# Fixed eight-slot image ring with a separate identity ring, and group-wise collection of statistics, in the quantised conv and batch-norm block

A Trainium2 kernel in raw Bass, reviewed for correctness before it was run.

## The reference

~~~python
import numpy as np
import jax
import jax.numpy as jnp
def _softmax(x, axis=-1):
    return jax.nn.softmax(x, axis=axis)
def _gelu(x):
    return jax.nn.gelu(x, approximate=True)
def _silu(x):
    return jax.nn.silu(x)
def _sigmoid(x):
    return jax.nn.sigmoid(x)
def _layernorm(x, axis=-1, eps=1e-5):
    m = jnp.mean(x, axis=axis, keepdims=True)
    v = jnp.var(x, axis=axis, keepdims=True)
    return (x - m) / jnp.sqrt(v + eps)
def _scatter_add(tgt, idx, src, axis=0):
    return tgt.at[idx].add(src)
def _segment_sum(src, seg, n):
    return jax.ops.segment_sum(src, seg, n)
kernel_name = 'mk_conv_seq_d1_conv_nchw128_f72050'
def setup_inputs(seed: int = 0):
    np.random.seed(seed)
    _w = jnp.asarray
    def _rec_inputs():
        import jax
        import jax.numpy as jnp
        _gk = jax.random.key(seed)
        x = -0.0003957 + 1 * jax.random.normal(jax.random.fold_in(_gk, 1), (32, 128, 56, 56), jnp.float32)
        return x
    x = _rec_inputs()
    def _L0_conv_setup():
        import jax, jax.numpy as jnp
        import numpy as np
        WL_W = 8
        WL_A = 8
        EPS = 1e-05
        def _quant_ste(x, bits):
            n = float(2 ** (bits - 1) - 1)
            s = jnp.max(jnp.abs(x)) + 1e-12
            xq = jnp.round(x / s * n) / n * s
            return x + jax.lax.stop_gradient(xq - x)
        def _qconv(x, w):
            xq = _quant_ste(x, WL_A)
            wq = _quant_ste(w, WL_W)
            return jax.lax.conv_general_dilated(xq, wq, window_strides=(1, 1), padding=((1, 1), (1, 1)), dimension_numbers=('NCHW', 'OIHW', 'NCHW'))
        def _bn(x, gamma, beta):
            mean = jnp.mean(x, axis=(0, 2, 3), keepdims=True)
            var = jnp.var(x, axis=(0, 2, 3), keepdims=True)
            xn = (x - mean) * jax.lax.rsqrt(var + EPS)
            return xn * gamma[None, :, None, None] + beta[None, :, None, None]
        key = jax.random.key(seed)
        ks = jax.random.split(key, 3)
        B, C, H, W = (32, 128, 56, 56)
        return {'x': jax.random.normal(ks[0], (B, C, H, W), dtype=jnp.float32), 'w1': jax.random.normal(ks[1], (C, C, 3, 3), dtype=jnp.float32) * 0.05, 'gamma1': jnp.ones((C,), dtype=jnp.float32), 'beta1': jnp.zeros((C,), dtype=jnp.float32), 'w2': jax.random.normal(ks[2], (C, C, 3, 3), dtype=jnp.float32) * 0.05, 'gamma2': jnp.ones((C,), dtype=jnp.float32), 'beta2': jnp.zeros((C,), dtype=jnp.float32)}
    _L0_conv_all = _L0_conv_setup()
    _L0_conv_in = {k: v for k, v in _L0_conv_all.items() if k in ('w1', 'gamma1', 'beta1', 'w2', 'gamma2', 'beta2', )}
    del _L0_conv_all
    return {
        "x": x,
        "L0_conv_w1": _L0_conv_in["w1"],
        "L0_conv_gamma1": _L0_conv_in["gamma1"],
        "L0_conv_beta1": _L0_conv_in["beta1"],
        "L0_conv_w2": _L0_conv_in["w2"],
        "L0_conv_gamma2": _L0_conv_in["gamma2"],
        "L0_conv_beta2": _L0_conv_in["beta2"],
    }
def reference(x, L0_conv_w1, L0_conv_gamma1, L0_conv_beta1, L0_conv_w2, L0_conv_gamma2, L0_conv_beta2):
    import jax
    import jax.numpy as jnp
    def _L0_conv_ref(x, w1, gamma1, beta1, w2, gamma2, beta2):
        import jax, jax.numpy as jnp
        import numpy as np
        WL_W = 8
        WL_A = 8
        EPS = 1e-05
        def _quant_ste(x, bits):
            n = float(2 ** (bits - 1) - 1)
            s = jnp.max(jnp.abs(x)) + 1e-12
            xq = jnp.round(x / s * n) / n * s
            return x + jax.lax.stop_gradient(xq - x)
        def _qconv(x, w):
            xq = _quant_ste(x, WL_A)
            wq = _quant_ste(w, WL_W)
            return jax.lax.conv_general_dilated(xq, wq, window_strides=(1, 1), padding=((1, 1), (1, 1)), dimension_numbers=('NCHW', 'OIHW', 'NCHW'))
        def _bn(x, gamma, beta):
            mean = jnp.mean(x, axis=(0, 2, 3), keepdims=True)
            var = jnp.var(x, axis=(0, 2, 3), keepdims=True)
            xn = (x - mean) * jax.lax.rsqrt(var + EPS)
            return xn * gamma[None, :, None, None] + beta[None, :, None, None]
        identity = x
        out = _qconv(x, w1)
        out = _bn(out, gamma1, beta1)
        out = jax.nn.relu(out)
        out = _qconv(out, w2)
        out = _bn(out, gamma2, beta2)
        out = out + identity
        return jax.nn.relu(out)
    def _gn(v, G=32, eps=1e-5):
        B_, C_, H_, W_ = v.shape
        g = v.reshape(B_, G, C_ // G, H_, W_)
        m = jnp.mean(g, axis=(2, 3, 4), keepdims=True)
        s = jnp.var(g, axis=(2, 3, 4), keepdims=True)
        return ((g - m) / jnp.sqrt(s + eps)).reshape(v.shape)
    def _ln_c(v, eps=1e-6):
        m = jnp.mean(v, axis=1, keepdims=True)
        s = jnp.var(v, axis=1, keepdims=True)
        return (v - m) / jnp.sqrt(s + eps)
    def _ln_t(v, eps=1e-5):
        m = jnp.mean(v, axis=-1, keepdims=True)
        s = jnp.var(v, axis=-1, keepdims=True)
        return (v - m) / jnp.sqrt(s + eps)
    def _to_tokens(v):
        B_, C_, H_, W_ = v.shape
        return v.reshape(B_, C_, H_ * W_).transpose(0, 2, 1)
    def _from_tokens(t, like):
        B_, C_, H_, W_ = like.shape
        return t.transpose(0, 2, 1).reshape(B_, C_, H_, W_)
    x = _L0_conv_ref(x, L0_conv_w1, L0_conv_gamma1, L0_conv_beta1, L0_conv_w2, L0_conv_gamma2, L0_conv_beta2)
    return x
_drawn_inputs = setup_inputs
def setup_inputs(seed=0):
    import zlib
    import numpy as np
    out = dict(_drawn_inputs(seed))
    spreads = {'L0_conv_gamma1': (1.0, 0.2),
     'L0_conv_beta1': (0.0, 0.1),
     'L0_conv_gamma2': (1.0, 0.2),
     'L0_conv_beta2': (0.0, 0.1)}
    factors = {}
    for name, (base, spread) in spreads.items():
        noise = np.random.default_rng([zlib.crc32(name.encode()), seed]).standard_normal(out[name].shape)
        drawn = base * np.exp(spread * noise) if base else spread * noise
        out[name] = jnp.asarray(drawn.astype(out[name].dtype))
    for name, factor in factors.items():
        out[name] = (out[name] * factor).astype(out[name].dtype)
    return out
~~~

## The kernel before

This version passed the check below.

~~~python
from contextlib import ExitStack
import numpy as np
import concourse.bass as bass
from concourse import mybir
ALU = mybir.AluOpType
ACT = mybir.ActivationFunctionType
AX = mybir.AxisListType
F32 = mybir.dt.float32
BF16 = mybir.dt.bfloat16
RMAX = bass.bass_isa.ReduceOp.max
P = 128
LEVELS = 127.0
MAGIC = 12582912.0
TINY = 1e-12
EPS = 1e-5
G = 4
RING = 12
XS = 4
YS = RING - XS
RG = RING // G
ROWS = 8
def conv_bn_block(nc, x, w1, gamma1, beta1, w2, gamma2, beta2, out):
    B, C, H, W = x.shape
    assert C == P and w1.shape == (P, P, 3, 3) and B % 8 == 0 and H % ROWS == 0
    HW = H * W
    CH = H // ROWS
    CN = ROWS * W
    NG = B // G
    TAPS = 9
    HP, WP = H + 2, W + 2
    BD, AD = 6, 2
    GB = (B - RING) // G
    GC = GB + (B - RING) // G
    GD = GC + (B - YS) // G
    KEPT_B = B - RING
    KEPT_C = B - YS
    assert (GD * G) % RING == XS and (GD * G) % B == 0
    YG = YS // G
    x_d = x.rearrange("b c h w -> c b (h w)")
    w1_d, w2_d = (w.rearrange("o c h w -> o (c h w)") for w in (w1, w2))
    out_d = out.rearrange("b c h w -> c b (h w)")
    y1_d = nc.dram_tensor("y1_spill", (P, B, HW), F32, kind="Internal").ap()
    y2_d = nc.dram_tensor("y2_spill", (P, B, HW), F32, kind="Internal").ap()
    with ExitStack() as ctx:
        def sb(name, shape, dt):
            return ctx.enter_context(nc.sbuf_tensor(name, shape, dt))
        def sem(name):
            return ctx.enter_context(nc.semaphore(name))
        ring = sb("ring", [P, RING, HW], F32)
        quant = sb("quant", [P, 2, HP, WP], BF16)
        w_raw = sb("w_raw", [P, 2, P * TAPS], F32)
        w_q = sb("w_q", [P, 2, P * TAPS], BF16)
        w_t = sb("w_t", [P, 2, TAPS, P], BF16)
        ident = sb("ident", [P, P], BF16)
        stats = sb("stats", [P, G, CH, BD], F32)
        moments = sb("moments", [P, B, AD], F32)
        spread = sb("spread", [P, BD], F32)
        total = sb("total", [P, AD], F32)
        x_max = sb("x_max", [P, B], F32)
        y_max = sb("y_max", [P, B], F32)
        par = sb("par", [P, 4], F32)
        magic = sb("magic", [P, 1], F32)
        w_part = sb("w_part", [P, 2], F32)
        x_part = sb("x_part", [P, 1], F32)
        z_part = sb("z_part", [P, 1], F32)
        w_range = sb("w_range", [P, 2], F32)
        x_range = sb("x_range", [P, 1], F32)
        z_range = sb("z_range", [P, 1], F32)
        w_steps = sb("w_steps", [P, 2], F32)
        x_steps = sb("x_steps", [P, 1], F32)
        sink = sb("sink", [P, 1], F32)
        names = ("ge_zero", "sign1", "gamma1_abs", "within", "var", "unit", "var_eps", "root", "r", "rr", "scale1",
                 "shift1", "scale2", "shift2", "offset", "top", "z_steps", "z_scale", "z_bias")
        numbers = sb("numbers", [P, len(names)], F32)
        def v(name):
            k = names.index(name)
            return numbers[:, k:k + 1]
        bank = [ctx.enter_context(nc.psum_tensor(f"bank{c}", [P, 512], F32)) for c in range(CH)]
        loaded = [sem(f"loaded{j}") for j in range(G)]
        x_loaded = [sem(f"x_loaded{j}") for j in range(G)]
        stored = [sem(f"stored{j}") for j in range(G)]
        w_loaded = sem("w_loaded")
        par_loaded = sem("par_loaded")
        ident_zero = sem("ident_zero")
        ident_ready = sem("ident_ready")
        const_ready = sem("const_ready")
        range_found = sem("range_found")
        part_max = sem("part_max")
        all_max = sem("all_max")
        w_rate = sem("w_rate")
        w_scaled = sem("w_scaled")
        w_rounded = sem("w_rounded")
        w_turned = sem("w_turned")
        w_copied = sem("w_copied")
        rate_ready = sem("rate_ready")
        scaled = sem("scaled")
        q_ready = sem("q_ready")
        chunk_ready = sem("chunk_ready")
        evicted = sem("evicted")
        stats_done = sem("stats_done")
        sum_done = sem("sum_done")
        relu_done = sem("relu_done")
        step = sem("step")
        var_ready = sem("var_ready")
        root = sem("root")
        item_counted = sem("item_counted")
        max_found = sem("max_found")
        block = ctx.enter_context(nc.Block())
        def slot(group, j):
            return (group % RG) * G + j
        def image(group, j):
            return (group % NG) * G + j
        def load_target(g_group):
            return (g_group + 1) * 16
        SB = KEPT_B // G
        SC = KEPT_C // G
        @block.sync
        def _(sp):
            def load(src, group, j, first=False):
                if not first:
                    sp.wait_ge(loaded[j], load_target(group - 1))
                sp.dma_start(ring[:, bass.ds(slot(group, j), 1), :],
                             src[:, bass.ds(image(group, j), 1), :]).then_inc(loaded[j], 16)
            def store(dst, group, j):
                return sp.dma_start(dst[:, bass.ds(image(group, j), 1), :],
                                    ring[:, bass.ds(slot(group, j), 1), :]).then_inc(stored[j], 16)
            for group in range(RG):
                for j in range(G):
                    load(x_d, group, j, first=(group == 0))
            with sp.Fori(RG, NG) as i:
                for j in range(G):
                    sp.wait_ge(range_found, (i - RG) * G + j + 1)
                    load(x_d, i, j)
            def spill_and_load(first_group, groups, dst, src, stores_before, evicts_before, stats_before, loads):
                with sp.Fori(0, groups) as i:
                    for j in range(G):
                        pos = i * G + j
                        sp.wait_ge(evicted, evicts_before + (pos + 1) * CH)
                        store(dst, first_group + i, j)
                        sp.wait_ge(item_counted, stats_before + pos + 1)
                        if stats_before == 0:
                            sp.wait_ge(max_found, pos + 1)
                        sp.wait_ge(stored[j], (stores_before + i + 1) * 16)
                        if loads:
                            load(src, first_group + i + RG, j)
            spill_and_load(GB, SB, y1_d, x_d, 0, CH, 0, True)
            nload = NG - RG
            spill_and_load(GC, nload, y2_d, y1_d, SB, CH + B * CH, B, True)
            if SC > nload:
                spill_and_load(GC + nload, SC - nload, y2_d, None, SB + nload,
                               CH + B * CH + nload * G * CH, B + nload * G, False)
            for j in range(G):
                sp.dma_start(ring[:, j, :], x_d[:, j, :]).then_inc(x_loaded[j], 16)
            def next_identity(i, j):
                sp.wait_ge(sum_done, i * G + j + 1)
                sp.wait_ge(x_loaded[j], (i + 1) * 16)
                sp.dma_start(ring[:, bass.ds(j, 1), :],
                             x_d[:, bass.ds((i + 1) * G + j, 1), :]).then_inc(x_loaded[j], 16)
            with sp.Fori(0, NG - YG) as i:
                for j in range(G):
                    next_identity(i, j)
                    sp.wait_ge(stored[j], (SB + SC + i + 1) * 16)
                    sp.wait_ge(loaded[j], load_target(GD + YG - 1 + i))
                    sp.dma_start(ring[:, bass.ds(XS + (i % YG) * G + j, 1), :],
                                 y2_d[:, bass.ds((i + YG) * G + j, 1), :]).then_inc(loaded[j], 16)
            with sp.Fori(NG - YG, NG - 1) as i:
                for j in range(G):
                    next_identity(i, j)
            for j in range(G):
                sp.wait_ge(stored[j], (SB + SC + NG) * 16)
        @block.gpsimd
        def _(pool):
            nc.gpsimd.memset(ident[:], 0.0).then_inc(ident_zero, 1)
            pool.wait_ge(ident_zero, 1)
            nc.gpsimd.affine_select(out=ident[:], in_=ident[:], compare_op=ALU.not_equal, fill=1.0, base=0,
                                    pattern=[[-1, P]], channel_multiplier=1).then_inc(ident_ready, 1)
            pool.wait_ge(part_max, 1)
            nc.gpsimd.partition_all_reduce(w_range[:], w_part[:], P, RMAX).then_inc(all_max, 1)
            pool.wait_ge(part_max, 2)
            nc.gpsimd.partition_all_reduce(x_range[:], x_part[:], P, RMAX).then_inc(all_max, 1)
            pool.wait_ge(part_max, 3)
            nc.gpsimd.partition_all_reduce(z_range[:], z_part[:], P, RMAX).then_inc(all_max, 1)
        @block.tensor
        def _(pe):
            pe.wait_ge(ident_ready, 1)
            for n in range(2):
                pe.wait_ge(w_rounded, n + 1)
                taps = w_q[:, n, :].rearrange("p (c t) -> p t c", t=TAPS)
                for t in range(TAPS):
                    turned = bank[2 * n + t // 8][:].bitcast(BF16)
                    mm = pe.transpose(turned[:, (t % 8) * P:(t % 8 + 1) * P], taps[:, t, :], ident[:])
                mm.then_inc(w_turned, 1)
            def convolve(n):
                with pe.Fori(0, B // 2) as i:
                    for j in range(2):
                        item = n * B + i * 2 + j
                        pe.wait_ge(q_ready, item + 1)
                        for c in range(CH):
                            pe.wait_ge(evicted, item * CH + c + 1)
                            for t in range(TAPS):
                                ky, kx = t // 3, t % 3
                                mm = pe.matmul(bank[c][:, 0:CN], w_t[:, n, t, :],
                                               quant[:, j, c * ROWS + ky:c * ROWS + ky + ROWS, kx:kx + W],
                                               start=(t == 0), stop=(t == TAPS - 1))
                            mm.then_inc(chunk_ready, 1)
            pe.wait_ge(w_copied, 2)
            convolve(0)
            convolve(1)
        @block.scalar
        def _(act):
            act.dma_start(w_raw[:, 0, :], w1_d).then_inc(w_loaded, 16)
            act.dma_start(w_raw[:, 1, :], w2_d).then_inc(w_loaded, 16)
            for k, vec in enumerate((gamma1, beta1, gamma2, beta2)):
                act.dma_start(par[:, k:k + 1], vec.rearrange("(p o) -> p o", o=1)).then_inc(par_loaded, 16)
            act.wait_ge(w_rate, 1)
            for n in range(2):
                nc.scalar.activation(w_raw[:, n, :], w_raw[:, n, :], ACT.Identity, bias=magic[:],
                                     scale=w_steps[:, n:n + 1]).then_inc(w_scaled, 1)
            for n in range(2):
                act.wait_ge(w_turned, n + 1)
                nc.scalar.copy(w_t[:, n, 0:8, :], bank[2 * n][:].bitcast(BF16).rearrange("p (t o) -> p t o", o=P))
                last = nc.scalar.copy(w_t[:, n, 8, :], bank[2 * n + 1][:].bitcast(BF16)[:, 0:P])
                last.then_inc(w_copied, 1)
            act.wait_ge(w_copied, 2)
            nc.scalar.copy(sink[:], magic[:]).then_inc(evicted, CH)
            def scale_item(n, first_group, i, j):
                group = first_group + i
                here = ring[:, bass.ds(slot(group, j), 1), :]
                act.wait_ge(loaded[j], load_target(group))
                if n == 0:
                    op = nc.scalar.activation(here, here, ACT.Identity, bias=magic[:], scale=x_steps[:])
                else:
                    op = nc.scalar.activation(here, here, ACT.Relu, bias=v("z_bias"), scale=v("z_scale"))
                op.then_inc(scaled, 1)
            def copy_chunks(n, first_group, i, j):
                group = first_group + i
                item = n * B + i * G + j
                for c in range(CH):
                    act.wait_ge(chunk_ready, item * CH + c + 1)
                    nc.scalar.copy(ring[:, bass.ds(slot(group, j), 1), c * CN:(c + 1) * CN],
                                   bank[c][:, 0:CN].rearrange("p (o n) -> p o n", o=1)).then_inc(evicted, 1)
            def turn(n, first_group, i, last):
                for j in range(G):
                    if j + 1 < G:
                        scale_item(n, first_group, i, j + 1)
                    elif not last:
                        scale_item(n, first_group, i + 1, 0)
                    copy_chunks(n, first_group, i, j)
            for n, first_group in ((0, GB), (1, GC)):
                act.wait_ge(rate_ready, n + 1)
                scale_item(n, first_group, 0, 0)
                with act.Fori(0, NG - 1) as i:
                    turn(n, first_group, i, False)
                turn(n, first_group, NG - 1, True)
                act.wait_ge(var_ready, n + 1)
                nc.scalar.activation(v("root"), v("var_eps"), ACT.Sqrt).then_inc(root, 1)
            act.wait_ge(rate_ready, 3)
            with act.Fori(0, NG) as i:
                for j in range(G):
                    here = ring[:, bass.ds(XS + (i % YG) * G + j, 1), :]
                    act.wait_ge(sum_done, i * G + j + 1)
                    nc.scalar.activation(here, here, ACT.Relu, bias=v("shift2")).then_inc(relu_done, 1)
                    act.wait_ge(relu_done, i * G + j + 1)
                    act.wait_ge(stored[j], (SB + SC + i) * 16)
                    act.dma_start(out_d[:, bass.ds(i * G + j, 1), :], here).then_inc(stored[j], 16)
        @block.vector
        def _(dve):
            links = [0]
            def link(op):
                links[0] += 1
                op.then_inc(step, 1)
                dve.wait_ge(step, links[0])
            nc.vector.memset(magic[:], MAGIC)
            link(nc.vector.memset(quant[:], 0.0))
            dve.wait_ge(w_loaded, 32)
            nc.vector.tensor_reduce(w_part[:], w_raw[:], AX.X, ALU.max,
                                    apply_absolute_value=True).then_inc(part_max, 1)
            dve.wait_ge(par_loaded, 64)
            link(nc.vector.tensor_scalar(v("ge_zero"), par[:, 0:1], 0.0, None, ALU.is_ge))
            link(nc.vector.tensor_scalar(v("sign1"), v("ge_zero"), 2.0, -1.0, ALU.mult, ALU.add))
            link(nc.vector.tensor_tensor(v("gamma1_abs"), par[:, 0:1], v("sign1"), ALU.mult))
            dve.wait_ge(all_max, 1)
            link(nc.vector.tensor_scalar(w_range[:], w_range[:], TINY, None, ALU.add))
            link(nc.vector.reciprocal(w_steps[:], w_range[:]))
            nc.vector.tensor_scalar(w_steps[:], w_steps[:], LEVELS, None, ALU.mult).then_inc(w_rate, 1)
            def x_ranges(lo, hi):
                with dve.Fori(lo, hi) as i:
                    for j in range(G):
                        dve.wait_ge(loaded[j], load_target(i))
                        nc.vector.tensor_reduce(x_max[:, bass.ds(i * G + j, 1)],
                                                ring[:, bass.ds(slot(i, j), 1), :], AX.X, ALU.max,
                                                apply_absolute_value=True).then_inc(range_found, 1)
            x_ranges(0, 2)
            dve.wait_ge(w_scaled, 1)
            nc.vector.tensor_scalar(w_q[:, 0, :], w_raw[:, 0, :], MAGIC, v("sign1"),
                                    ALU.subtract, ALU.mult).then_inc(w_rounded, 1)
            dve.wait_ge(w_scaled, 2)
            nc.vector.tensor_scalar(w_q[:, 1, :], w_raw[:, 1, :], MAGIC, None,
                                    ALU.subtract).then_inc(w_rounded, 1)
            x_ranges(2, NG)
            dve.wait_ge(range_found, B)
            nc.vector.tensor_reduce(x_part[:], x_max[:], AX.X, ALU.max).then_inc(part_max, 1)
            dve.wait_ge(all_max, 2)
            link(nc.vector.tensor_scalar(x_range[:], x_range[:], TINY, None, ALU.add))
            link(nc.vector.reciprocal(x_steps[:], x_range[:]))
            nc.vector.tensor_scalar(x_steps[:], x_steps[:], LEVELS, None, ALU.mult).then_inc(rate_ready, 1)
            def round_item(n, first_group, i, j, reuse):
                group = first_group + i
                item = n * B + i * G + j
                dve.wait_ge(scaled, item + 1)
                if reuse:
                    dve.wait_ge(chunk_ready, (item - 1) * CH)
                here = ring[:, bass.ds(slot(group, j), 1), :].rearrange("p o (h w) -> p (o h) w", w=W)
                inside = quant[:, j % 2, 1:H + 1, 1:W + 1]
                if n == 0:
                    op = nc.vector.tensor_scalar(inside, here, MAGIC, None, ALU.subtract)
                else:
                    op = nc.vector.tensor_scalar(inside, here, MAGIC, MAGIC, ALU.add, ALU.subtract)
                op.then_inc(q_ready, 1)
            def item_stats(n, first_group, i, j):
                group = first_group + i
                pos = i * G + j
                here = ring[:, bass.ds(slot(group, j), 1), :]
                for c in range(CH):
                    dve.wait_ge(evicted, CH + (n * B + pos) * CH + c + 1)
                    op = nc.vector.bn_stats(stats[:, j, c, :], here[:, :, c * CN:(c + 1) * CN])
                op.then_inc(item_counted, 1)
                if n == 0:
                    nc.vector.tensor_reduce(y_max[:, bass.ds(pos, 1)], here, AX.X, ALU.max).then_inc(max_found, 1)
                dve.wait_ge(item_counted, n * B + pos + 1)
                nc.vector.bn_aggr(moments[:, bass.ds(pos, 1), :],
                                  stats[:, j, :, :].rearrange("p c s -> p (c s)")).then_inc(stats_done, 1)
            def turn(n, first_group, i, last):
                for j in range(G):
                    if j + 1 < G:
                        round_item(n, first_group, i, j + 1, True)
                    elif not last:
                        round_item(n, first_group, i + 1, 0, True)
                    item_stats(n, first_group, i, j)
            def batch_norm(n, gamma, beta, x_rng):
                dve.wait_ge(stats_done, (n + 1) * B)
                link(nc.vector.bn_stats(spread[:], moments[:, :, 0]))
                link(nc.vector.bn_aggr(total[:], spread[:]))
                link(nc.vector.tensor_reduce(v("within"), moments[:, :, 1], AX.X, ALU.add))
                link(nc.vector.scalar_tensor_tensor(v("var"), v("within"), 1.0 / B, total[:, 1:2], ALU.mult, ALU.add))
                link(nc.vector.tensor_scalar(v("unit"), x_rng, 1.0 / LEVELS, None, ALU.mult))
                link(nc.vector.tensor_scalar(v("unit"), v("unit"), w_range[:, n:n + 1], 1.0 / LEVELS,
                                             ALU.mult, ALU.mult))
                link(nc.vector.tensor_scalar(v("var_eps"), v("var"), v("unit"), v("unit"), ALU.mult, ALU.mult))
                op = nc.vector.tensor_scalar(v("var_eps"), v("var_eps"), EPS, None, ALU.add)
                op.then_inc(var_ready, 1)
                dve.wait_ge(root, n + 1)
                link(nc.vector.reciprocal(v("r"), v("root")))
                link(nc.vector.tensor_scalar(v("rr"), v("r"), v("r"), v("var_eps"), ALU.mult, ALU.mult))
                link(nc.vector.tensor_scalar(v("rr"), v("rr"), -0.5, 1.5, ALU.mult, ALU.add))
                link(nc.vector.tensor_scalar(v("r"), v("r"), v("rr"), v("unit"), ALU.mult, ALU.mult))
                link(nc.vector.tensor_tensor(v(f"scale{n + 1}"), v("r"), gamma, ALU.mult))
                link(nc.vector.tensor_tensor(v("offset"), total[:, 0:1], v(f"scale{n + 1}"), ALU.mult))
                link(nc.vector.tensor_tensor(v(f"shift{n + 1}"), beta, v("offset"), ALU.subtract))
            for n, first_group in ((0, GB), (1, GC)):
                dve.wait_ge(rate_ready, n + 1)
                round_item(n, first_group, 0, 0, reuse=(n == 1))
                with dve.Fori(0, NG - 1) as i:
                    turn(n, first_group, i, False)
                turn(n, first_group, NG - 1, True)
                if n == 0:
                    batch_norm(0, v("gamma1_abs"), par[:, 1:2], x_range[:])
                    dve.wait_ge(max_found, B)
                    link(nc.vector.tensor_reduce(v("top"), y_max[:], AX.X, ALU.max))
                    link(nc.vector.tensor_scalar(v("top"), v("top"), v("scale1"), v("shift1"), ALU.mult, ALU.add))
                    nc.vector.tensor_scalar(z_part[:], v("top"), 0.0, None, ALU.max).then_inc(part_max, 1)
                    dve.wait_ge(all_max, 3)
                    link(nc.vector.tensor_scalar(z_range[:], z_range[:], TINY, None, ALU.add))
                    link(nc.vector.reciprocal(v("z_steps"), z_range[:]))
                    link(nc.vector.tensor_scalar(v("z_steps"), v("z_steps"), LEVELS, None, ALU.mult))
                    link(nc.vector.tensor_tensor(v("z_scale"), v("scale1"), v("z_steps"), ALU.mult))
                    nc.vector.tensor_tensor(v("z_bias"), v("shift1"), v("z_steps"), ALU.mult).then_inc(rate_ready, 1)
            batch_norm(1, par[:, 2:3], par[:, 3:4], z_range[:])
            nc.vector.tensor_copy(sink[:], v("shift2")).then_inc(rate_ready, 1)
            with dve.Fori(0, NG) as i:
                for j in range(G):
                    here = ring[:, bass.ds(XS + (i % YG) * G + j, 1), :]
                    dve.wait_ge(loaded[j], load_target(GD + i))
                    dve.wait_ge(x_loaded[j], (i + 1) * 16)
                    nc.vector.scalar_tensor_tensor(here, here, v("scale2"), ring[:, bass.ds(j, 1), :],
                                                   ALU.mult, ALU.add).then_inc(sum_done, 1)
def kernel(**inputs):
    import concourse.bacc as bacc
    from concourse.bass_utils import run_bass_kernel_spmd
    names = ["x", "L0_conv_w1", "L0_conv_gamma1", "L0_conv_beta1", "L0_conv_w2", "L0_conv_gamma2", "L0_conv_beta2"]
    nc = bacc.Bacc("TRN2", target_bir_lowering=False, num_devices=1)
    arrays, args = {}, []
    for name in names:
        a = np.ascontiguousarray(inputs[name])
        arrays[f"in_{name}"] = a
        args.append(nc.dram_tensor(f"in_{name}", a.shape, mybir.dt.from_np(a.dtype), kind="ExternalInput").ap())
    shape = arrays["in_x"].shape
    args.append(nc.dram_tensor("out_0", shape, F32, kind="ExternalOutput").ap())
    conv_bn_block(nc, *args)
    result = run_bass_kernel_spmd(nc, [arrays], core_ids=[0])
    return result.results[0]["out_0"]
~~~

## The change

The change replaces the twelve-slot ring, whose slot was computed at run time, with eight slots addressed statically as `ring[:, j, :]`. A four-slot `x_ring` is added for the identity input of the last pass. Per-image maxima and moments first go to small fixed tiles, `x_found` and `found`, and are copied once per group into `x_max` and `moments`. The aim is to remove register-addressed operands from most compute instructions, and to drop waits that the single-buffered group order already implies.

~~~diff
--- before.py
+++ after.py
@@ -12,13 +12,10 @@
 LEVELS = 127.0
 MAGIC = 12582912.0
 TINY = 1e-12
 EPS = 1e-5
-G = 4
-RING = 12
+G = 8
 XS = 4
-YS = RING - XS
-RG = RING // G
 ROWS = 8
 def conv_bn_block(nc, x, w1, gamma1, beta1, w2, gamma2, beta2, out):
     B, C, H, W = x.shape
     assert C == P and w1.shape == (P, P, 3, 3) and B % 8 == 0 and H % ROWS == 0
@@ -28,15 +25,10 @@
     NG = B // G
     TAPS = 9
     HP, WP = H + 2, W + 2
     BD, AD = 6, 2
-    GB = (B - RING) // G
-    GC = GB + (B - RING) // G
-    GD = GC + (B - YS) // G
-    KEPT_B = B - RING
-    KEPT_C = B - YS
-    assert (GD * G) % RING == XS and (GD * G) % B == 0
-    YG = YS // G
+    KEPT = NG - 1
+    GA, GB, GC, GD = 0, KEPT, 2 * KEPT, 3 * KEPT
     x_d = x.rearrange("b c h w -> c b (h w)")
     w1_d, w2_d = (w.rearrange("o c h w -> o (c h w)") for w in (w1, w2))
     out_d = out.rearrange("b c h w -> c b (h w)")
     y1_d = nc.dram_tensor("y1_spill", (P, B, HW), F32, kind="Internal").ap()
@@ -45,20 +37,22 @@
         def sb(name, shape, dt):
             return ctx.enter_context(nc.sbuf_tensor(name, shape, dt))
         def sem(name):
             return ctx.enter_context(nc.semaphore(name))
-        ring = sb("ring", [P, RING, HW], F32)
+        ring = sb("ring", [P, G, HW], F32)
+        x_ring = sb("x_ring", [P, XS, HW], F32)
         quant = sb("quant", [P, 2, HP, WP], BF16)
         w_raw = sb("w_raw", [P, 2, P * TAPS], F32)
         w_q = sb("w_q", [P, 2, P * TAPS], BF16)
         w_t = sb("w_t", [P, 2, TAPS, P], BF16)
         ident = sb("ident", [P, P], BF16)
         stats = sb("stats", [P, G, CH, BD], F32)
-        moments = sb("moments", [P, B, AD], F32)
+        found = sb("found", [P, G, AD + 1], F32)
+        moments = sb("moments", [P, B, AD + 1], F32)
         spread = sb("spread", [P, BD], F32)
         total = sb("total", [P, AD], F32)
+        x_found = sb("x_found", [P, G], F32)
         x_max = sb("x_max", [P, B], F32)
-        y_max = sb("y_max", [P, B], F32)
         par = sb("par", [P, 4], F32)
         magic = sb("magic", [P, 1], F32)
         w_part = sb("w_part", [P, 2], F32)
         x_part = sb("x_part", [P, 1], F32)
@@ -76,9 +70,9 @@
             k = names.index(name)
             return numbers[:, k:k + 1]
         bank = [ctx.enter_context(nc.psum_tensor(f"bank{c}", [P, 512], F32)) for c in range(CH)]
         loaded = [sem(f"loaded{j}") for j in range(G)]
-        x_loaded = [sem(f"x_loaded{j}") for j in range(G)]
+        x_loaded = [sem(f"x_loaded{j}") for j in range(XS)]
         stored = [sem(f"stored{j}") for j in range(G)]
         w_loaded = sem("w_loaded")
         par_loaded = sem("par_loaded")
         ident_zero = sem("ident_zero")
@@ -96,79 +90,67 @@
         scaled = sem("scaled")
         q_ready = sem("q_ready")
         chunk_ready = sem("chunk_ready")
         evicted = sem("evicted")
-        stats_done = sem("stats_done")
         sum_done = sem("sum_done")
         relu_done = sem("relu_done")
         step = sem("step")
         var_ready = sem("var_ready")
         root = sem("root")
+        aggregated = sem("aggregated")
         item_counted = sem("item_counted")
+        kept = sem("kept")
         max_found = sem("max_found")
         block = ctx.enter_context(nc.Block())
-        def slot(group, j):
-            return (group % RG) * G + j
-        def image(group, j):
-            return (group % NG) * G + j
-        def load_target(g_group):
-            return (g_group + 1) * 16
-        SB = KEPT_B // G
-        SC = KEPT_C // G
+        def first_image(group):
+            return (group % NG) * G
+        def load_target(group):
+            return (group + 1) * 16
         @block.sync
         def _(sp):
-            def load(src, group, j, first=False):
-                if not first:
-                    sp.wait_ge(loaded[j], load_target(group - 1))
-                sp.dma_start(ring[:, bass.ds(slot(group, j), 1), :],
-                             src[:, bass.ds(image(group, j), 1), :]).then_inc(loaded[j], 16)
-            def store(dst, group, j):
-                return sp.dma_start(dst[:, bass.ds(image(group, j), 1), :],
-                                    ring[:, bass.ds(slot(group, j), 1), :]).then_inc(stored[j], 16)
-            for group in range(RG):
-                for j in range(G):
-                    load(x_d, group, j, first=(group == 0))
-            with sp.Fori(RG, NG) as i:
-                for j in range(G):
-                    sp.wait_ge(range_found, (i - RG) * G + j + 1)
+            def load(src, group, j):
+                sp.dma_start(ring[:, j:j + 1, :],
+                             src[:, bass.ds(first_image(group) + j, 1), :]).then_inc(loaded[j], 16)
+            for j in range(G):
+                load(x_d, 0, j)
+            with sp.Fori(1, NG) as i:
+                for j in range(G):
+                    sp.wait_ge(range_found, (i - 1) * G + j + 1)
                     load(x_d, i, j)
-            def spill_and_load(first_group, groups, dst, src, stores_before, evicts_before, stats_before, loads):
-                with sp.Fori(0, groups) as i:
+            def spill_and_load(n, first_group, dst, src):
+                with sp.Fori(0, KEPT) as i:
                     for j in range(G):
-                        pos = i * G + j
-                        sp.wait_ge(evicted, evicts_before + (pos + 1) * CH)
-                        store(dst, first_group + i, j)
-                        sp.wait_ge(item_counted, stats_before + pos + 1)
-                        if stats_before == 0:
-                            sp.wait_ge(max_found, pos + 1)
-                        sp.wait_ge(stored[j], (stores_before + i + 1) * 16)
-                        if loads:
-                            load(src, first_group + i + RG, j)
-            spill_and_load(GB, SB, y1_d, x_d, 0, CH, 0, True)
-            nload = NG - RG
-            spill_and_load(GC, nload, y2_d, y1_d, SB, CH + B * CH, B, True)
-            if SC > nload:
-                spill_and_load(GC + nload, SC - nload, y2_d, None, SB + nload,
-                               CH + B * CH + nload * G * CH, B + nload * G, False)
-            for j in range(G):
-                sp.dma_start(ring[:, j, :], x_d[:, j, :]).then_inc(x_loaded[j], 16)
+                        item = n * B + i * G + j
+                        sp.wait_ge(evicted, CH + (item + 1) * CH)
+                        sp.dma_start(dst[:, bass.ds(first_image(first_group + i) + j, 1), :],
+                                     ring[:, j:j + 1, :]).then_inc(stored[j], 16)
+                        sp.wait_ge(item_counted, item + 1)
+                        if n == 0:
+                            sp.wait_ge(max_found, item + 1)
+                        sp.wait_ge(stored[j], (n * KEPT + i + 1) * 16)
+                        load(src, first_group + i + 1, j)
+            spill_and_load(0, GB, y1_d, x_d)
+            spill_and_load(1, GC, y2_d, y1_d)
+            def identity(i, j, k):
+                sp.dma_start(x_ring[:, k:k + 1, :],
+                             x_d[:, bass.ds(first_image(GD + i) + j, 1), :]).then_inc(x_loaded[k], 16)
             def next_identity(i, j):
                 sp.wait_ge(sum_done, i * G + j + 1)
-                sp.wait_ge(x_loaded[j], (i + 1) * 16)
-                sp.dma_start(ring[:, bass.ds(j, 1), :],
-                             x_d[:, bass.ds((i + 1) * G + j, 1), :]).then_inc(x_loaded[j], 16)
-            with sp.Fori(0, NG - YG) as i:
+                if j < G - XS:
+                    identity(i, j + XS, j)
+                else:
+                    identity(i + 1, j + XS - G, j - (G - XS))
+            for j in range(XS):
+                identity(0, j, j)
+            with sp.Fori(0, NG - 1) as i:
                 for j in range(G):
                     next_identity(i, j)
-                    sp.wait_ge(stored[j], (SB + SC + i + 1) * 16)
-                    sp.wait_ge(loaded[j], load_target(GD + YG - 1 + i))
-                    sp.dma_start(ring[:, bass.ds(XS + (i % YG) * G + j, 1), :],
-                                 y2_d[:, bass.ds((i + YG) * G + j, 1), :]).then_inc(loaded[j], 16)
-            with sp.Fori(NG - YG, NG - 1) as i:
-                for j in range(G):
-                    next_identity(i, j)
+                    sp.wait_ge(stored[j], (2 * KEPT + i + 1) * 16)
+                    load(y2_d, GD + i + 1, j)
+            for j in range(G - XS):
+                next_identity(NG - 1, j)
             for j in range(G):
-                sp.wait_ge(stored[j], (SB + SC + NG) * 16)
+                sp.wait_ge(stored[j], (2 * KEPT + NG) * 16)
         @block.gpsimd
         def _(pool):
             nc.gpsimd.memset(ident[:], 0.0).then_inc(ident_zero, 1)
             pool.wait_ge(ident_zero, 1)
@@ -222,48 +204,42 @@
                 last = nc.scalar.copy(w_t[:, n, 8, :], bank[2 * n + 1][:].bitcast(BF16)[:, 0:P])
                 last.then_inc(w_copied, 1)
             act.wait_ge(w_copied, 2)
             nc.scalar.copy(sink[:], magic[:]).then_inc(evicted, CH)
-            def scale_item(n, first_group, i, j):
-                group = first_group + i
-                here = ring[:, bass.ds(slot(group, j), 1), :]
+            def scale_item(n, group, j):
+                here = ring[:, j, :]
                 act.wait_ge(loaded[j], load_target(group))
                 if n == 0:
                     op = nc.scalar.activation(here, here, ACT.Identity, bias=magic[:], scale=x_steps[:])
                 else:
                     op = nc.scalar.activation(here, here, ACT.Relu, bias=v("z_bias"), scale=v("z_scale"))
                 op.then_inc(scaled, 1)
-            def copy_chunks(n, first_group, i, j):
-                group = first_group + i
-                item = n * B + i * G + j
-                for c in range(CH):
-                    act.wait_ge(chunk_ready, item * CH + c + 1)
-                    nc.scalar.copy(ring[:, bass.ds(slot(group, j), 1), c * CN:(c + 1) * CN],
-                                   bank[c][:, 0:CN].rearrange("p (o n) -> p o n", o=1)).then_inc(evicted, 1)
             def turn(n, first_group, i, last):
                 for j in range(G):
                     if j + 1 < G:
-                        scale_item(n, first_group, i, j + 1)
+                        scale_item(n, first_group + i, j + 1)
                     elif not last:
-                        scale_item(n, first_group, i + 1, 0)
-                    copy_chunks(n, first_group, i, j)
+                        scale_item(n, first_group + i + 1, 0)
+                    item = n * B + i * G + j
+                    for c in range(CH):
+                        act.wait_ge(chunk_ready, item * CH + c + 1)
+                        nc.scalar.copy(ring[:, j, c * CN:(c + 1) * CN], bank[c][:, 0:CN]).then_inc(evicted, 1)
             for n, first_group in ((0, GB), (1, GC)):
                 act.wait_ge(rate_ready, n + 1)
-                scale_item(n, first_group, 0, 0)
+                scale_item(n, first_group, 0)
                 with act.Fori(0, NG - 1) as i:
                     turn(n, first_group, i, False)
                 turn(n, first_group, NG - 1, True)
                 act.wait_ge(var_ready, n + 1)
                 nc.scalar.activation(v("root"), v("var_eps"), ACT.Sqrt).then_inc(root, 1)
             act.wait_ge(rate_ready, 3)
             with act.Fori(0, NG) as i:
                 for j in range(G):
-                    here = ring[:, bass.ds(XS + (i % YG) * G + j, 1), :]
+                    here = ring[:, j:j + 1, :]
                     act.wait_ge(sum_done, i * G + j + 1)
                     nc.scalar.activation(here, here, ACT.Relu, bias=v("shift2")).then_inc(relu_done, 1)
                     act.wait_ge(relu_done, i * G + j + 1)
-                    act.wait_ge(stored[j], (SB + SC + i) * 16)
-                    act.dma_start(out_d[:, bass.ds(i * G + j, 1), :], here).then_inc(stored[j], 16)
+                    act.dma_start(out_d[:, bass.ds(first_image(GD + i) + j, 1), :], here).then_inc(stored[j], 16)
         @block.vector
         def _(dve):
             links = [0]
             def link(op):
@@ -286,60 +262,69 @@
             def x_ranges(lo, hi):
                 with dve.Fori(lo, hi) as i:
                     for j in range(G):
                         dve.wait_ge(loaded[j], load_target(i))
-                        nc.vector.tensor_reduce(x_max[:, bass.ds(i * G + j, 1)],
-                                                ring[:, bass.ds(slot(i, j), 1), :], AX.X, ALU.max,
+                        nc.vector.tensor_reduce(x_found[:, j:j + 1], ring[:, j, :], AX.X, ALU.max,
                                                 apply_absolute_value=True).then_inc(range_found, 1)
-            x_ranges(0, 2)
+                    dve.wait_ge(range_found, (i + 1) * G)
+                    nc.vector.tensor_copy(x_max[:, bass.ds(i * G, G)], x_found[:]).then_inc(kept, 1)
+            x_ranges(0, 1)
             dve.wait_ge(w_scaled, 1)
             nc.vector.tensor_scalar(w_q[:, 0, :], w_raw[:, 0, :], MAGIC, v("sign1"),
                                     ALU.subtract, ALU.mult).then_inc(w_rounded, 1)
             dve.wait_ge(w_scaled, 2)
             nc.vector.tensor_scalar(w_q[:, 1, :], w_raw[:, 1, :], MAGIC, None,
                                     ALU.subtract).then_inc(w_rounded, 1)
-            x_ranges(2, NG)
-            dve.wait_ge(range_found, B)
+            x_ranges(1, NG)
+            dve.wait_ge(kept, NG)
             nc.vector.tensor_reduce(x_part[:], x_max[:], AX.X, ALU.max).then_inc(part_max, 1)
             dve.wait_ge(all_max, 2)
             link(nc.vector.tensor_scalar(x_range[:], x_range[:], TINY, None, ALU.add))
             link(nc.vector.reciprocal(x_steps[:], x_range[:]))
             nc.vector.tensor_scalar(x_steps[:], x_steps[:], LEVELS, None, ALU.mult).then_inc(rate_ready, 1)
-            def round_item(n, first_group, i, j, reuse):
-                group = first_group + i
-                item = n * B + i * G + j
+            def round_item(n, item, j, reuse=True):
                 dve.wait_ge(scaled, item + 1)
                 if reuse:
                     dve.wait_ge(chunk_ready, (item - 1) * CH)
-                here = ring[:, bass.ds(slot(group, j), 1), :].rearrange("p o (h w) -> p (o h) w", w=W)
+                here = ring[:, j, :].rearrange("p (h w) -> p h w", w=W)
                 inside = quant[:, j % 2, 1:H + 1, 1:W + 1]
                 if n == 0:
                     op = nc.vector.tensor_scalar(inside, here, MAGIC, None, ALU.subtract)
                 else:
                     op = nc.vector.tensor_scalar(inside, here, MAGIC, MAGIC, ALU.add, ALU.subtract)
                 op.then_inc(q_ready, 1)
-            def item_stats(n, first_group, i, j):
-                group = first_group + i
-                pos = i * G + j
-                here = ring[:, bass.ds(slot(group, j), 1), :]
-                for c in range(CH):
-                    dve.wait_ge(evicted, CH + (n * B + pos) * CH + c + 1)
-                    op = nc.vector.bn_stats(stats[:, j, c, :], here[:, :, c * CN:(c + 1) * CN])
-                op.then_inc(item_counted, 1)
+            def aggregate(j):
+                nc.vector.bn_aggr(found[:, j, 0:AD],
+                                  stats[:, j, :, :].rearrange("p c s -> p (c s)")).then_inc(aggregated, 1)
+            def keep(n, i, lo, hi):
+                nc.vector.tensor_copy(moments[:, bass.ds(i * G + lo, hi - lo), :],
+                                      found[:, lo:hi, :]).then_inc(kept, 1)
+            def turn(n, i, last):
+                for j in range(G):
+                    item = n * B + i * G + j
+                    if j > 0:
+                        dve.wait_ge(item_counted, item)
+                    if j + 1 < G or not last:
+                        round_item(n, item + 1, (j + 1) % G)
+                    if j > 0:
+                        aggregate(j - 1)
+                    for c in range(CH):
+                        dve.wait_ge(evicted, CH + item * CH + c + 1)
+                        op = nc.vector.bn_stats(stats[:, j, c, :], ring[:, j, c * CN:(c + 1) * CN])
+                    op.then_inc(item_counted, 1)
+                    if n == 0:
+                        nc.vector.tensor_reduce(found[:, j, AD:AD + 1], ring[:, j, :], AX.X,
+                                                ALU.max).then_inc(max_found, 1)
+                dve.wait_ge(item_counted, n * B + (i + 1) * G)
                 if n == 0:
-                    nc.vector.tensor_reduce(y_max[:, bass.ds(pos, 1)], here, AX.X, ALU.max).then_inc(max_found, 1)
-                dve.wait_ge(item_counted, n * B + pos + 1)
-                nc.vector.bn_aggr(moments[:, bass.ds(pos, 1), :],
-                                  stats[:, j, :, :].rearrange("p c s -> p (c s)")).then_inc(stats_done, 1)
-            def turn(n, first_group, i, last):
-                for j in range(G):
-                    if j + 1 < G:
-                        round_item(n, first_group, i, j + 1, True)
-                    elif not last:
-                        round_item(n, first_group, i + 1, 0, True)
-                    item_stats(n, first_group, i, j)
+                    dve.wait_ge(max_found, (i + 1) * G)
+                dve.wait_ge(aggregated, n * B + (i + 1) * G - 1)
+                keep(n, i, 0, G - 1)
+                aggregate(G - 1)
+                dve.wait_ge(aggregated, n * B + (i + 1) * G)
+                keep(n, i, G - 1, G)
             def batch_norm(n, gamma, beta, x_rng):
-                dve.wait_ge(stats_done, (n + 1) * B)
+                dve.wait_ge(kept, NG + (n + 1) * 2 * NG)
                 link(nc.vector.bn_stats(spread[:], moments[:, :, 0]))
                 link(nc.vector.bn_aggr(total[:], spread[:]))
                 link(nc.vector.tensor_reduce(v("within"), moments[:, :, 1], AX.X, ALU.add))
                 link(nc.vector.scalar_tensor_tensor(v("var"), v("within"), 1.0 / B, total[:, 1:2], ALU.mult, ALU.add))
@@ -356,18 +341,17 @@
                 link(nc.vector.tensor_scalar(v("r"), v("r"), v("rr"), v("unit"), ALU.mult, ALU.mult))
                 link(nc.vector.tensor_tensor(v(f"scale{n + 1}"), v("r"), gamma, ALU.mult))
                 link(nc.vector.tensor_tensor(v("offset"), total[:, 0:1], v(f"scale{n + 1}"), ALU.mult))
                 link(nc.vector.tensor_tensor(v(f"shift{n + 1}"), beta, v("offset"), ALU.subtract))
-            for n, first_group in ((0, GB), (1, GC)):
+            for n in range(2):
                 dve.wait_ge(rate_ready, n + 1)
-                round_item(n, first_group, 0, 0, reuse=(n == 1))
+                round_item(n, n * B, 0, reuse=(n == 1))
                 with dve.Fori(0, NG - 1) as i:
-                    turn(n, first_group, i, False)
-                turn(n, first_group, NG - 1, True)
+                    turn(n, i, False)
+                turn(n, NG - 1, True)
                 if n == 0:
                     batch_norm(0, v("gamma1_abs"), par[:, 1:2], x_range[:])
-                    dve.wait_ge(max_found, B)
-                    link(nc.vector.tensor_reduce(v("top"), y_max[:], AX.X, ALU.max))
+                    link(nc.vector.tensor_reduce(v("top"), moments[:, :, AD], AX.X, ALU.max))
                     link(nc.vector.tensor_scalar(v("top"), v("top"), v("scale1"), v("shift1"), ALU.mult, ALU.add))
                     nc.vector.tensor_scalar(z_part[:], v("top"), 0.0, None, ALU.max).then_inc(part_max, 1)
                     dve.wait_ge(all_max, 3)
                     link(nc.vector.tensor_scalar(z_range[:], z_range[:], TINY, None, ALU.add))
@@ -378,12 +362,12 @@
             batch_norm(1, par[:, 2:3], par[:, 3:4], z_range[:])
             nc.vector.tensor_copy(sink[:], v("shift2")).then_inc(rate_ready, 1)
             with dve.Fori(0, NG) as i:
                 for j in range(G):
-                    here = ring[:, bass.ds(XS + (i % YG) * G + j, 1), :]
+                    here = ring[:, j, :]
                     dve.wait_ge(loaded[j], load_target(GD + i))
-                    dve.wait_ge(x_loaded[j], (i + 1) * 16)
-                    nc.vector.scalar_tensor_tensor(here, here, v("scale2"), ring[:, bass.ds(j, 1), :],
+                    dve.wait_ge(x_loaded[j % XS], (i * (G // XS) + j // XS + 1) * 16)
+                    nc.vector.scalar_tensor_tensor(here, here, v("scale2"), x_ring[:, j % XS, :],
                                                    ALU.mult, ALU.add).then_inc(sum_done, 1)
 def kernel(**inputs):
     import concourse.bacc as bacc
     from concourse.bass_utils import run_bass_kernel_spmd
~~~

## The check

The check is the build for the chip, then a run in the instruction-level simulator with its race detector on. The run must end, and the outputs must be finite and agree with the reference within bounds. The ways it can end:

A. it passes
B. a data race: two accesses to the same memory (SBUF, PSUM or DRAM) that nothing orders, a PSUM bank conflict among them
C. a semaphore race: a wait that different increments can meet, or an increment or clear that is not ordered with a wait and can change what the wait sees
D. deadlock or hang: instructions wait on each other for ever, whether the build finds the cycle, the simulator stops, or the run times out
E. NaN or inf turns up in an output or on the way
F. wrong values: finite, but they differ from the reference by more than the check allows
G. a read of memory that was never written or still holds another tile's data, or an access out of bounds
H. the build refuses the kernel: no space, an operand or instruction that the hardware rules do not allow, or a check of the builder such as low-precision accumulation
I. the chip stops the program with an error

## The review, before the run

With B=32, G=8 and CH=7 the constants are NG=4, KEPT=3, GB=3, GC=6, GD=9.

**Group order.**
- Pass A loads groups 0–3.
- Conv 1 handles groups 3–6, images 24, 0, 8, 16. It spills 3–5 and keeps images 16–23 in the ring.
- Conv 2 handles groups 6–9 and reloads y1 for images 24, 0, 8, exactly the spilled ones. It spills y2 for 16, 24, 0 and keeps 8–15.
- The last pass handles groups 9–12: images 8–15 in place, then 16, 24, 0. `first_image(GD + i)` agrees for y2, x and out.

**`loaded[j]`.** The explicit wait before each load is gone, so a chain must replace it.
- Pass A: `range_found` follows the Vector wait on the previous load.
- Convs: `evicted` follows ACT's wait on `loaded[j]`.
- Last pass: `sum_done` follows the Vector wait.
- One load per semaphore is in flight. The final value is 13·16, the target of group 12.

**`stored[j]`.** There are 3+3 spills and 4 outputs, and the last wait is `(2 * KEPT + NG) * 16` = 160. ACT no longer waits on `stored[j]` before its output DMA. SP waits for that store before `load(y2_d, GD + i + 1, j)`, and the next store depends on that load.

**`x_loaded[k]`.** Item (i, j) is load number 2i + j//4 + 1 on k = j%4, which matches the Vector wait. SP overwrites `x_ring[k]` only after `sum_done` of the item four earlier. The tail loop issues the last four identities.

**Ring reuse in the convs.** SP waits for `evicted`, its own store, `item_counted`, and for n=0 `max_found`, before reloading. ACT's `scale_item` for the next group's slot 0 needs only item 0 of the current group to be finished, so there is no cycle.

**`quant` and banks.** G is even, so j%2 equals item parity. `round_item` for item+1 waits for `chunk_ready` at item·CH. The PE waits on `evicted` are unchanged.

**Vector counts.**
- `aggregated` is n·32+(i+1)·8−1 before the first `keep` and one more before the second.
- `kept` gives 4 from the ranges and 8 per conv, so `batch_norm` waits for 12 and 20.
- `aggregate(j - 1)` comes after the wait on `item_counted` for that item.

**`found` reuse.** The wait on `aggregated` after `aggregate(G - 1)` also shows that the seven-slot copy has finished before the next turn writes slot 0. Slot 7 is rewritten only after later `item_counted` waits. In conv 2 column AD holds finite old maxima.

**Space, shapes and numerics.** The two rings total 150,528 bytes per partition, as before. The whole is about 185 KB, below the roughly 208 KiB that the Trainium skill's SBUF page calls usable. `[P,7,3]`, `[P,8]` and `[P,448]` operands match. Arithmetic is unchanged, and the top value now comes from `moments[:, :, AD]`. More distinct wait expressions per loop body is a small build risk.

**Least trusted place: `x_ranges`.** `tensor_copy(x_max[:, bass.ds(i * G, G)], x_found[:])` reads all eight columns. The next trip's `tensor_reduce(x_found[:, j:j + 1], ...)` rewrites them after only a wait on `loaded[j]`.
- That load was released by `range_found`, before the copy, so no semaphore orders the copy's read before the new write. `kept` is awaited only after the last trip.
- What remains is program order on one in-order engine. The Trainium skill's VectorE page reports stale data for a same-engine read after write. This is a write after read: the copy has consumed its inputs before the reduce can deliver a result over 3136 elements.
- The read after write here is guarded by `dve.wait_ge(range_found, (i + 1) * G)`.
- If the detector demands a completed wait for anti-dependences on one engine too, this is the first report. Values would be right either way.

A pass is the more likely result, with that one reservation.

A 0.58, B 0.29, C 0.03, D 0.03, E 0.01, F 0.02, G 0.01, H 0.02, I 0.01

Forecast: A

## The result

The version failed with a data race.

~~~text
RaceCondition: Single-core race (core 0)
WRITE(x_found) without proper synchronization with prior op READ(x_found) which is DVE instruction #18, but this WRITE is only synchronized with DVE instructions through #17.
Prior Instruction I-2170 : DVE TensorCopy wait:S[range_found]>=8 out=[dt.float32@x_max_set:[[32, 128], [1, 8]]] in=[dt.float32@x_found_set:[[8, 128], [1, 8]]]  update:S[kept]++1
Current Instruction I-2187 : DVE TensorReduce wait:S[loaded0]>=R[DVE_tmp_2184] out=[dt.float32@x_found_set:[[8, 128], [1, 1]]] in=[dt.float32@ring_set:[[25088, 128], [1, 3136]]] op=AluOpType.max axis=AxisListType.X apply_absolute_value=True  update:S[range_found]++1
~~~

## The repair

A later version passed the same check. Against the failing version:

~~~diff
--- before.py
+++ after.py
@@ -267,6 +267,7 @@
                                                 apply_absolute_value=True).then_inc(range_found, 1)
                     dve.wait_ge(range_found, (i + 1) * G)
                     nc.vector.tensor_copy(x_max[:, bass.ds(i * G, G)], x_found[:]).then_inc(kept, 1)
+                    dve.wait_ge(kept, i + 1)
             x_ranges(0, 1)
             dve.wait_ge(w_scaled, 1)
             nc.vector.tensor_scalar(w_q[:, 0, :], w_raw[:, 0, :], MAGIC, v("sign1"),
@@ -322,6 +323,7 @@
                 aggregate(G - 1)
                 dve.wait_ge(aggregated, n * B + (i + 1) * G)
                 keep(n, i, G - 1, G)
+                dve.wait_ge(kept, NG + 2 * (n * NG + i + 1))
             def batch_norm(n, gamma, beta, x_rng):
                 dve.wait_ge(kept, NG + (n + 1) * 2 * NG)
                 link(nc.vector.bn_stats(spread[:], moments[:, :, 0]))
~~~

## Which parts matter

Each of these was run through the same check:

- only the part of the repair at lines 270 to 270 (from `x_ranges(0, 1)`) of the failing version: passed the check
- only the part of the repair at lines 325 to 325 (from `def batch_norm(n, gamma, beta, x_rng):`) of the failing version: failed with a data race, as before

## Why

**The fault.** `x_found` is one eight-column staging tile that is filled again for every group. Inside `x_ranges` the Vector engine runs these lines:

- `nc.vector.tensor_reduce(x_found[:, j:j + 1], ring[:, j, :], AX.X, ALU.max, ...)` writes column j, eight times.
- `dve.wait_ge(range_found, (i + 1) * G)` waits for those eight writes.
- `nc.vector.tensor_copy(x_max[:, bass.ds(i * G, G)], x_found[:]).then_inc(kept, 1)` reads all eight columns.

The next group's reduce then writes column 0 after waiting only on `loaded[j]`. The copy signals completion on `kept`. Nothing waits on `kept` until `dve.wait_ge(kept, NG)`, after the last trip.

The wait on `loaded[j]` cannot stand in for it. SP issues that load after `range_found` reaches `(i - 1) * G + j + 1`, which a reduce increments before the copy is issued.

The version before had no such reuse. Each reduce wrote its own column of `x_max` once.

**The message, counted out.** The Vector instructions that come first are:

- two memsets (1, 2)
- the `w_part` reduce (3)
- `ge_zero`, `sign1`, `gamma1_abs` (4 to 6)
- the `w_range` add, the reciprocal and the `w_steps` scaling (7 to 9)
- the eight reduces of `x_ranges(0, 1)` (10 to 17)
- the copy (18)

So "DVE instruction #18" is the copy of group 0, and its printed wait `S[range_found]>=8` fits i=0. That same wait is why the engine is "only synchronized with DVE instructions through #17": the eighth reduce is #17.

The current instruction waits on `loaded0`, so it is a j=0 reduce. The reduces of `x_ranges(0, 1)` come before the copy, so this is the first reduce of `x_ranges(1, NG)`, at i=1. The two `w_q` operations stand between the pair. Their waits on `w_scaled` are met by ScalarE and say nothing about the copy. By the same lines the pattern recurs between later trips, although the report stops at the first.

**The repair.** The line `dve.wait_ge(kept, i + 1)` at the end of each `x_ranges` trip removes the race. Copy i is the (i+1)-th increment of `kept`, so the wait holds the engine until that copy has finished, both between the two calls and between trips. This is a real ordering of the read before the overwrite, not merely a way to quiet the check. That line alone passed the check.

The other line, `dve.wait_ge(kept, NG + 2 * (n * NG + i + 1))` in `turn`, has nothing to do with this fault. Alone, it still failed with a data race, and without it the version passed.

By the code it is redundant. The wait on `aggregated` after `aggregate(G - 1)` covers the first `keep`, which was issued earlier. Slot 7 is rewritten only after `item_counted` waits on `bn_stats` instructions issued after the second `keep`.

**Not settled.** No run shows the values that the failing version would have produced.

## On a chip

Harm on a chip is not shown and looks unlikely. By the code, the copy reads eight elements per partition, and the overwriting reduce must first take in 3136 elements on the same in-order engine. The Trainium skill's VectorE page measures stale data for a same-engine read after write without a semaphore, but gives no measurement for a write after read, so this rests on the code and remains open.

## The review in hindsight

The review named the tile, the two instructions and the missing wait exactly ("`kept` is awaited only after the last trip"), gave B 0.29, and then forecast A.

The step that went wrong was to rest the forecast on "What remains is program order on one in-order engine", followed by "the copy has consumed its inputs before the reduce can deliver a result". That is an argument about what the hardware would do, while the check asks for an ordering by semaphore. The review did say that the detector might demand a completed wait here, but without support it took the exemption of a write after read on one engine to be the likelier case.

The review used a stricter standard elsewhere. For `found` it closed the same kind of reuse by pointing at the wait on `aggregated` and the later `item_counted` waits. The passing version also held to that standard: `stats[:, j, c, :]` is rewritten only after `item_counted` waits on instructions issued after the `bn_aggr` that read it. Holding `x_found` to this rule left no line that closed it.

It described the pair as successive trips only. The first pair actually crosses from `x_ranges(0, 1)` to `x_ranges(1, NG)`, with the `w_q` operations between. Its finding that reuse of `found` is ordered was right, as the run of the first repair line alone confirms.

## What to carry to other kernels

When per-item results move from a write-once array into a small staging tile that is refilled each trip, look for the wait that orders the copy out before the next fill. In hand-synchronised code this race detector reported a write after read even between two instructions of one in-order engine, so program order does not close the question. A wait on the writers that feed the copy does not cover the copy itself. Check for a wait that follows from the copy's own completion, directly on its increment or through other engines. In this kernel a wait on a later Vector compute instruction also satisfied the check for `found`; that does not carry over to a copy made by DMA, or to an increment on a sequencer-only instruction such as a `nop` with no wait or drain before it.
